# A change to a kernel

A Trainium2 kernel in raw Bass for eight cores. Each change is traced through the code before it is run; then its result is given, and at the end why.

## The inputs

From the reference program:

~~~python
kernel_name = 'mk_seq_preln_d1_jaxref_1024_7fe36c'
def setup_inputs(seed: int = 0):
    np.random.seed(seed)
    _w = jnp.asarray
    def _L0_attn_setup():
        import jax, jax.numpy as jnp
        import numpy as np
        C_EXP = 8.0
        key = jax.random.key(seed)
        k1, k2, k3, k4 = jax.random.split(key, 4)
        B, T, D = (8, 4096, 1024)
        x = jax.random.normal(k1, (B, T, D), dtype=jnp.float32)
        W_r = jax.random.normal(k2, (D, D), dtype=jnp.float32) * (1.0 / np.sqrt(D))
        W_i = jax.random.normal(k3, (D, D), dtype=jnp.float32) * (1.0 / np.sqrt(D))
        lambd = jax.random.normal(k4, (D,), dtype=jnp.float32)
        return {'x': x, 'W_r': W_r, 'W_i': W_i, 'lambd': lambd}
    _L0_attn_in = _L0_attn_setup()
    def _L0_ffn_setup():
        import jax, jax.numpy as jnp
        import numpy as np
        EPS = 1e-06
        LN_EPS = 1e-05
        def _absmean_core(W):
            gamma = jnp.mean(jnp.abs(W)) + EPS
            Ws = W / gamma
            Wq = jnp.sign(Ws) * jnp.minimum(jnp.round(jnp.abs(Ws)), 1.0)
            return (Wq, gamma)
        @jax.custom_vjp
        def absmean(W):
            return _absmean_core(W)[0]
        def _absmean_fwd(W):
            Wq, gamma = _absmean_core(W)
            return (Wq, gamma)
        def _absmean_bwd(gamma, g):
            return (g / gamma,)
        absmean.defvjp(_absmean_fwd, _absmean_bwd)
        def layernorm(x, w, b, eps=LN_EPS):
            mu = jnp.mean(x, axis=-1, keepdims=True)
            var = jnp.mean((x - mu) ** 2, axis=-1, keepdims=True)
            return (x - mu) * jax.lax.rsqrt(var + eps) * w + b
        key = jax.random.key(seed)
        k1, k2, k3 = jax.random.split(key, 3)
        d, h = (1024, 4096)
        B, T = (8, 2048)
        return {'x': jax.random.normal(k1, (B, T, d), jnp.float32), 'W_fc': jax.random.normal(k2, (h, d), jnp.float32), 'ln_w': jnp.ones((h,), jnp.float32), 'ln_b': jnp.zeros((h,), jnp.float32), 'W_proj': jax.random.normal(k3, (d, h), jnp.float32)}
    _L0_ffn_in = _L0_ffn_setup()
    _d = {
        "L0_attn_x": _L0_attn_in["x"],
        "L0_attn_W_r": _L0_attn_in["W_r"],
        "L0_attn_W_i": _L0_attn_in["W_i"],
        "L0_attn_lambd": _L0_attn_in["lambd"],
        "L0_ffn_W_fc": _L0_ffn_in["W_fc"],
        "L0_ffn_ln_w": _L0_ffn_in["ln_w"],
        "L0_ffn_ln_b": _L0_ffn_in["ln_b"],
        "L0_ffn_W_proj": _L0_ffn_in["W_proj"],
    }
    _x0 = _d["L0_attn_x"]
    _d["L0_attn_x"] = jax.random.normal(jax.random.fold_in(jax.random.key(seed), 1), (16, 2048, 1024), dtype=_x0.dtype)
    del _x0
    return _d
~~~

## The kernel

This version passes the check below. Parts that the changes do not touch are left out, as marked.

~~~python
import numpy as np
from contextlib import ExitStack
import concourse.bass as bass
import concourse.mybir as mybir
from concourse.bass_utils import run_bass_kernel_spmd
F32 = mybir.dt.float32
BF16 = mybir.dt.bfloat16
FP8 = mybir.dt.float8e4
I8 = mybir.dt.int8
AF = mybir.ActivationFunctionType
ALU = mybir.AluOpType
AXX = mybir.AxisListType.X
D = 1024
ND = 8
H = 4096
NH = 32
T = 512
NSUP = 8
EPS = 1e-5
QEPS = 1e-6
FC_PLACE = ("F0 G0 Q0 P0 F1 P1 P2 X0 F2 P3 X1 G1 F3 P4 X2 P5 "
            "F4 G2 P6 P7 F5 X3 L0 G3 F6 L1 R0 G4 F7 G5 G6 G7").split()
ABS_DVE = (3, 4, 5, 6, 7, 8, 9, 10, 11, 14, 16, 23, 27, 31)
def fc_steps():
    steps, loaded, summed, asked = [], 0, 0, {}
    free = set()
    def load(h):
        nonlocal loaded
        while loaded < NH and loaded % 8 in free:
            free.discard(loaded % 8)
            asked[loaded] = h
            loaded += 1
    nxt = 0
    for h in range(-1, NH):
        quant, sums = [], []
        upto = 4 if h < 0 else min(NH, 4 + -(-3 * (h + 1) // 2))
        while nxt < upto:
            quant.append(nxt)
            if FC_PLACE[nxt][0] == "P":
                free.add(int(FC_PLACE[nxt][1]))
                load(max(h, 0))
            nxt += 1
        todo = 0 if h < 0 or h == 20 else NH if h == 30 else 2
        while todo and summed in asked and asked[summed] + (1 if h == 30 else 4) <= h:
            n = summed
            on_dve = n % 3 != 2 if n < 9 else n % 4 == 3 and h < 22
            sums.append((n, "vector" if on_dve else "scalar"))
            free.add(n % 8)
            summed += 1
            load(h)
            todo -= 1
        steps.append((quant, sums))
    assert summed == NH and nxt == NH
    return steps
STEPS = fc_steps()
WP_SUMS = [s for _, sums in STEPS for s in sums]
def wp_of(n):
    return 8 + n if n < 24 else n - 24
def reload_slots():
    rot = [f"P{s}" for s in range(2, 8)] + ["A0", "A1", "Q0"]
    turn = {"A0": -3, "A1": -2, "Q0": -1}
    had = {f"P{s}": s for s in range(8)}
    slot, before = {}, {}
    for i in range(8, NH):
        z = min((z for z in rot if z[0] != "P" or 4 * int(z[1]) > i), key=lambda z: turn.get(z, int(z[1])))
        slot[i], before[i] = z, had.get(z)
        turn[z], had[z] = 100 + i, i
    return slot, before
RELOAD, RELOAD_BEFORE = reload_slots()
QB_ORDER = (3, 0, 1, 2)
def n_qa_fc(h):
    return h // 4 + 1 if h % 4 == 3 else h - h // 4 + 1
def n_qa_wp(i):
    return 8 + i // 4 + 1 if i % 4 == 3 else 24 + i - i // 4 + 1
def n_qb_wp(i):
    return NH + 4 * (i // 4) + QB_ORDER.index(i % 4) + 1
def n_abs_fc(h):
    return sum((j in ABS_DVE) == (h in ABS_DVE) for j in range(h + 1))
def n_abs_wp(n):
    eng = WP_SUMS[n][1]
    first = len(ABS_DVE) if eng == "vector" else NH - len(ABS_DVE)
    return first + sum(e == eng for _, e in WP_SUMS[:n + 1])
def n_st(k, which, c):
    return 8 * which + c + 1 if k == 0 else 16 + which * 4 + c // 2 + 1
def n_prep(k, which, c):
    return (2 * k + which) * 8 + c + 1
def n_add(k, c):
    return 7 * (k - 2) + max(c, 1)
def n_ln1(k, c):
    return (1, 2, 3, 3, 4, 4, 5, 5)[c] if k == 0 else 5 + (k - 1) * 8 + c + 1
def n_ln2(k, c):
    return c // 2 + 1 if k == 0 else 4 + (k - 1) * 8 + c + 1
def build_nc():
    nc = bass.Bass("TRN2", target_bir_lowering=False, detect_race_conditions=True)
    es = ExitStack()
    Xd = nc.dram_tensor("x", [NSUP, 128, ND * T], F32, kind="ExternalInput")
    WR = nc.dram_tensor("wr", [ND, 128, D], F32, kind="ExternalInput")
    WI = nc.dram_tensor("wi", [ND, 128, D], F32, kind="ExternalInput")
    WFC = nc.dram_tensor("wfc", [NH, 128, D], F32, kind="ExternalInput")
    WP = nc.dram_tensor("wp", [NH, 128, D], F32, kind="ExternalInput")
    LAM = nc.dram_tensor("lam", [128, ND], F32, kind="ExternalInput")
    LNW = nc.dram_tensor("lnw", [128, NH], F32, kind="ExternalInput")
    LNB = nc.dram_tensor("lnb", [128, NH], F32, kind="ExternalInput")
    Yd = nc.dram_tensor("y", [NSUP, 128, ND * T], F32, kind="ExternalOutput")
    sb = lambda name, shape, dt: es.enter_context(nc.sbuf_tensor(name, shape, dt))
    wr_q = sb("wr_q", [128, ND * D], BF16)
    wi_q = sb("wi_q", [128, ND * D], BF16)
    wfc_f = sb("wfc_f", [128, 8 * D], F32)
    wp_f = sb("wp_f", [128, 8 * D], F32)
    g_f = sb("g_f", [128, 8 * D], F32)
    xb = [sb("xb0", [128, ND * T], F32), sb("xb1", [128, ND * T], F32)]
    ln_f = [sb("ln0", [128, 2 * D], F32), sb("ln1", [128, 2 * D], F32)]
    t_a = sb("t_a", [128, 2 * T], F32)
    t_q = sb("t_q", [128, 2 * T], F32)
    rs_t = sb("rs_t", [128, T], F32)
    mb_t = sb("mb_t", [128, T], F32)
    r3_t = sb("r3_t", [128, 2 * T], F32)
    stx = sb("stx", [128, 2 * T], BF16)
    stq = sb("stq", [128, 2 * T], BF16)
# ... lines 120 to 132 left out
    acc = sb("acc", [128, 2 * NH], F32)
    thr = sb("thr", [128, 4], F32)
    cst = sb("cst", [128, 3], F32)
    gp = es.enter_context(nc.psum_tensor("gp", [128, 4 * T], F32))
    yp = es.enter_context(nc.psum_tensor("yp", [128, 2 * T], F32))
    pY = [yp[:, 0:T], yp[:, T:2 * T]]
    pS = es.enter_context(nc.psum_tensor("pS", [128, T], F32))
    pQ = es.enter_context(nc.psum_tensor("pQ", [128, T], F32))
# ... lines 141 to 147 left out
    stx_8 = stx[:, :].bitcast(I8)
    qi_place = [qi[:, 0:D], qi[:, D:2 * D], stx_8[:, 0:D], stx_8[:, D:2 * D]]
    ch = lambda buf, c: buf[:, c * T:(c + 1) * T]
    bank = lambda b: gp[:, b * T:(b + 1) * T]
    two = lambda ap: ap.rearrange("p (a t) -> p a t", a=2)
    both = lambda r: r[:, :].unsqueeze(1).to_broadcast([128, 2, T])
    regions = {"F": wfc_f, "P": wp_f, "G": g_f, "X": xb[1], "A": ln_f[0], "L": ln_f[1], "Q": gsq_f, "R": r3_t}
    def place(name):
        n = int(name[1])
        return regions[name[0]][:, n * D:(n + 1) * D]
    sem = lambda name: es.enter_context(nc.semaphore(name))
    d_x = [[sem(f"d_x{k}{c}") for c in range(ND)] for k in range(2)]
    d_lam, d_lnw, d_lnb = sem("d_lam"), sem("d_lnw"), sem("d_lnb")
    d_wr = [sem(f"d_wr{e}") for e in range(ND)]
    d_wi = [sem(f"d_wi{e}") for e in range(ND)]
    d_pl = {z: sem("d_" + z) for z in FC_PLACE}
    d_re = {z: sem("d_r" + z) for z in dict.fromkeys(RELOAD.values())}
    d_y = [sem(f"d_y{d}") for d in range(ND)]
    p_st, p_st3 = sem("p_st"), sem("p_st3")
    p_bc = [None, sem("p_bc1"), sem("p_bc2"), sem("p_bc3")]
    p_gate, p_fc, p_y, p_tot, p_cw = sem("p_gate"), sem("p_fc"), sem("p_y"), sem("p_tot"), sem("p_cw")
    a_step, a_clam, a_sq = sem("a_step"), sem("a_clam"), sem("a_sq")
    a_s = [None, sem("a_s1"), sem("a_s2")]
    a_hi = [None, sem("a_hi1"), sem("a_hi2")]
    a_so = [None, sem("a_so1"), sem("a_so2"), sem("a_so3")]
    a_m2 = [None, sem("a_m21"), sem("a_m22"), sem("a_m23")]
    a_mb = [None, sem("a_mb1"), sem("a_mb2"), sem("a_mb3")]
    a_rs = [None, sem("a_rs1"), sem("a_rs2"), sem("a_rs3")]
    a_gr, a_a, a_a2, a_l3, a_e5 = sem("a_gr"), sem("a_a"), sem("a_a2"), sem("a_l3"), sem("a_e5")
    a_gelu, a_gs, a_abs, a_qa = sem("a_gelu"), sem("a_gs"), sem("a_abs"), sem("a_qa")
    v_step, v_one, v_lnwb, v_cp = sem("v_step"), sem("v_one"), sem("v_lnwb"), sem("v_cp")
    v_var = [None, sem("v_var1"), sem("v_var2"), sem("v_var3")]
    v_mix = [None, sem("v_mix1"), sem("v_mix2"), sem("v_mix3")]
    v_ln1, v_ln2 = sem("v_ln1"), sem("v_ln2")
    v_sx = [None, sem("v_sx1"), sem("v_sx2")]
    v_ss = [None, sem("v_ss1"), sem("v_ss2")]
    v_lo = [None, sem("v_lo1"), sem("v_lo2")]
    v_q, v_qm, v_scan, v_x1 = sem("v_q"), sem("v_qm"), sem("v_scan"), sem("v_x1")
    v_gs, v_sc, v_ev0, v_ev = sem("v_gs"), sem("v_sc"), sem("v_ev0"), sem("v_ev")
    v_abs, v_inv, v_qa, v_qb, v_cwo, v_cw = (sem("v_abs"), sem("v_inv"), sem("v_qa"), sem("v_qb"),
                                             sem("v_cwo"), sem("v_cw"))
    sum_x = [None, ch(t_a, 0), rs_t[:, :]]
    sum_s = [None, ch(t_a, 1), mb_t[:, :]]
    sq_at = [None, [ch(t_q, 0), ch(t_q, 1)], [stx[:, :].bitcast(F32), stq[:, :].bitcast(F32)]]
    def x_landed(E, k, c):
        if k < 2:
            E.wait_ge(d_x[k][c & ~1], 16)
        else:
            E.wait_ge(d_x[k % 2][c], 16 * (k // 2 + (c % 2 == 0)))
    def abs_done(E, h):
        E.wait_ge(v_abs if h in ABS_DVE else a_abs, n_abs_fc(h))
    def qa_fc_done(E, h):
        E.wait_ge(v_qa if h % 4 == 3 else a_qa, n_qa_fc(h))
    def qa_wp_done(E, i):
        E.wait_ge(v_qa if i % 4 == 3 else a_qa, n_qa_wp(i))
    def wp_abs_done(E, n):
        E.wait_ge(v_abs if WP_SUMS[n][1] == "vector" else a_abs, n_abs_wp(n))
    wp_landed_value = lambda n: 32 + 16 * (n // 8)
    CW_AT = {3: (0, 1), 5: (1, 4)}
    of_s = lambda k, which: 2.0 if k < 2 else 1.0
    of_q = lambda k, which: 16 if k < 2 else 1
    halves = lambda row: row[:, :].bitcast(BF16)
    late = lambda k: 8 if k == 0 else 0
    def half_norms(h0):
        left, out = 2 * ND, {}
        for h in range(h0, NH - 1):
            out[h] = -(-left // (NH - 1 - h))
            left -= out[h]
        assert left == 0
        return out
    def sync(E):
        for c in range(0, ND, 2):
            E.dma_start(xb[0][:, c * T:(c + 2) * T], Xd[0, :, c * T:(c + 2) * T]).then_inc(d_x[0][c], 16)
        E.dma_start(lam_pp[:, :], LAM[:, :]).then_inc(d_lam, 16)
        E.dma_start(lnw_pp[:, :], LNW[:, :]).then_inc(d_lnw, 16)
        E.dma_start(lnb_pp[:, :], LNB[:, :]).then_inc(d_lnb, 16)
        E.wait_ge(d_wi[1], 16)
        for h in range(NH):
            E.dma_start(place(FC_PLACE[h]), WFC[h, :, :]).then_inc(d_pl[FC_PLACE[h]], 16)
        loaded, free = 0, set()
        def wp_load(n):
            E.dma_start(place(f"P{n % 8}"), WP[wp_of(n), :, :]).then_inc(d_pl[f"P{n % 8}"], 16)
        for quant, sums in STEPS:
            for h in quant:
                z = FC_PLACE[h]
                if z[0] == "X":
                    c = 2 * int(z[1])
                    qa_fc_done(E, h)
                    E.dma_start(xb[1][:, c * T:(c + 2) * T], Xd[1, :, c * T:(c + 2) * T]).then_inc(d_x[1][c], 16)
                if z[0] == "P":
                    free.add(int(z[1]))
                    while loaded < 8 and loaded in free:
                        qa_fc_done(E, FC_PLACE.index(f"P{loaded}"))
                        wp_load(loaded)
                        loaded += 1
            for n, _ in sums:
                if n < 24:
                    wp_abs_done(E, n)
                    wp_load(n + 8)
        for k in range(NSUP):
# ... lines 248 to 256 left out
    def gpsimd(E):
# ... lines 258 to 261 left out
        for i in range(8, NH):
            z = RELOAD[i]
            if RELOAD_BEFORE[i] is not None:
                qa_wp_done(E, RELOAD_BEFORE[i])
            elif z == "Q0":
                E.wait_ge(p_st3, 8)
            else:
                E.wait_ge(p_fc, NH)
            E.dma_start(place(z), WP[i, :, :]).then_inc(d_re[z], 16)
    def tensor(E):
        def gates_mm(k, e):
            q = e % 2
            for half, wq in ((0, wr_q), (1, wi_q)):
# ... lines 275 to 281 left out
                for d in range(ND):
                    if e == 0 and half == 0:
                        E.wait_ge(v_ln1, n_ln1(k, d))
                    m = E.matmul(bank(b), wq[:, e * D + d * 128:e * D + (d + 1) * 128], ch(ln[k % 2], d),
                                 start=(d == 0), stop=(d == ND - 1))
                    if half == 1 and d == ND - 1:
                        m.then_inc(p_gate, 1)
        def fc_group(k, h):
            b = h % 4
            if k == 0:
                E.wait_ge(v_qb, h + 1)
            if h >= 4:
                E.wait_ge(a_gelu, k * NH + h - 3)
# ... lines 295 to 303 left out
        def stat_pair(k, which, c, buf):
            E.wait_ge(a_sq, n_prep(k, which, c + 1))
            for first, src in ((0, stx), (64, stq)):
                for j in range(2):
                    m, one = ch(src, j), ones_bf
                    if first == 0:
                        m, one = ch(xb[k % 2], c + j), ones_f
                    mm = E.matmul(buf[first + 32 * j:first + 32 * j + 32, :], one[:, 0:32], m,
                                  start=(c == 0), stop=(c == ND - 2))
                    if first and j:
                        mm.then_inc(p_st, 1)
        def stat_full(c):
            E.wait_ge(a_sq, n_prep(0, 1, c))
            E.matmul(pS[:, :], ones_f[:, :], ch(xb[0], c), start=(c == 0), stop=(c == ND - 1))
            E.matmul(pQ[:, :], ones_bf[:, :], ch(stq, c % 2), start=(c == 0), stop=(c == ND - 1)).then_inc(p_st, 1)
        def spread(n, src, bS, bQ):
            parts = ch(halves(src), 1)
            E.matmul(bS[:, :], ones_bf[0:64, :], parts[0:64, :], start=True, stop=True)
            E.matmul(bQ[:, :], ones_bf[64:128, :], parts[64:128, :], start=True, stop=True).then_inc(p_bc[n], 1)
        def gather(k, which, bS, bQ):
            for b, src, n in ((bS, stx, 1), (bQ, stq, 2)):
                E.wait_ge(a_hi[which], 2 * (k - 2) + n)
                E.wait_ge(v_lo[which], 2 * (k - 2) + n)
                for j in range(2):
                    m = E.matmul(b[:, :], ones_bf[:, :], ch(src, j), start=(j == 0), stop=(j == 1))
            m.then_inc(p_bc[which], 1)
        def stat3(k, b):
# ... lines 331 to 336 left out
            for n in (0, 2):
                for first, src in ((0, lambda j: ch(g_sb, 4 * b + j)), (64, lambda j: ch(gsq, j))):
                    for j in (n, n + 1):
                        at = first + 32 * (j - n)
                        m = E.matmul(pS[at:at + 32, :], ones_bf[:, 0:32], src(j),
                                     start=(b == 0 and j < 2), stop=(b == NH // 4 - 1 and j >= 2))
                        if first and j == 3:
                            m.then_inc(p_st3, 1)
        def total(n):
            E.matmul(pY[0][:, 0:NH], ones_f[:, :], acc[:, n * NH:(n + 1) * NH], start=True, stop=True).then_inc(p_tot, 1)
        def feed(k):
            for h in range(NH):
                fc_group(k, h)
                if h >= 4 and h % 4 == 0:
                    stat3(k, h // 4 - 1)
                if k == 0 and h == 30:
                    for eng in ("scalar", "vector"):
                        wp_abs_done(E, max(n for n, s in enumerate(WP_SUMS) if s[1] == eng))
                    E.wait_ge(a_mb[1], 2)
                    total(1)
                n = h - late(k)
                if k == 0:
                    if n in (2, 4, 6, 8):
                        if n == 2:
                            E.wait_ge(v_inv, 1)
                        stat_pair(1, 0, n - 2, pY[0])
                    if n == 9:
                        E.wait_ge(v_mix[1], 1)
                        spread(1, rs_t, pY[0], pY[1])
                elif k + 1 < NSUP and n == 9:
                    E.wait_ge(v_ev0, k * ND)
                    gather(k + 1, 1, pY[0], pY[1])
        def y_part(k, d, kh0, kh1):
            b = d % 2
            if kh0 == 0:
# ... lines 372 to 381 left out
                if k == 0:
                    E.wait_ge(v_qb, NH + 4 * d + 4)
            for kh in range(kh0, kh1):
                if d == 0:
# ... lines 386 to 390 left out
        def half(k, n):
            y_part(k, n // 2, n % 2 * 16, n % 2 * 16 + 16)
        def cw_mm(d0, d1):
            if d0 == 0:
                E.wait_ge(v_var[3], 1)
                E.wait_ge(v_lnwb, 2)
            else:
                E.wait_ge(v_cwo, 1 if d0 == 1 else 2)
            for d in range(d0, d1):
                E.wait_ge(v_qb, NH + 4 * d + 4)
                for kh in range(NH):
                    m = E.matmul(pQ[:, 4 * d:4 * d + 4], wp_q[:, (d * NH + kh) * 128:(d * NH + kh + 1) * 128],
                                 lnwb[:, 4 * kh:4 * kh + 4], start=(kh == 0), stop=(kh == NH - 1))
            m.then_inc(p_cw, 1)
        def spread3(k):
            E.wait_ge(v_mix[3], k + 1)
            E.wait_ge(v_var[2], k + 1)
            spread(3, rs3_t, pS, pQ)
# ... lines 409 to 424 left out
        for k in range(1, NSUP):
            for e in range(ND):
# ... lines 427 to 433 left out
                else:
                    half(k - 1, e - 1 if k > 1 else e - 2)
                    if k == 1 and e in CW_AT:
                        cw_mm(*CW_AT[e])
                if k == 1 and e in (4, 6):
                    if e == 4:
                        E.wait_ge(a_mb[3], k)
# ... lines 441 to 472 left out
    def scalar(E):
        steps = 0
        def stepped():
            E.wait_ge(a_step, steps)
        def prep(k, which, c):
            sl = c % 2
            if which == 0:
                x_landed(E, k, c)
            else:
                E.wait_ge(v_x1, k * ND + c + 1)
            if k or which or c >= 2:
                before = (k, which, c - 2) if c >= 2 else (k, 0, ND - 2 + sl) if which else (k - 1, 1, ND - 2 + sl)
                E.wait_ge(p_st, n_st(*before))
            E.activation(ch(stq, sl), ch(xb[k % 2], c), AF.Square).then_inc(a_sq, 1)
        def square(k, which, c):
            if which == 1:
                if c == 0:
                    E.wait_ge(v_x1, k * ND)
                x_landed(E, k, c)
            else:
                E.wait_ge(v_x1, k * ND + c + 1)
                if c == 0:
                    E.wait_ge(p_bc[1], k)
            if c >= 2:
                E.wait_ge(v_ss[which], n_add(k, c - 2))
            E.activation(sq_at[which][c % 2], ch(xb[k % 2], c), AF.Square).then_inc(a_s[which], 1)
        def rounded_sums(k, which):
            E.wait_ge(v_sx[which], n_add(k, 7))
            if which == 2:
                E.wait_ge(v_ss[2], n_add(k, 6))
            else:
                E.wait_ge(p_bc[2], k - 1)
            E.activation(ch(stx, 0), sum_x[which], AF.Copy).then_inc(a_hi[which], 1)
            E.wait_ge(v_ss[which], n_add(k, 7))
            E.activation(ch(stq, 0), sum_s[which], AF.Copy).then_inc(a_hi[which], 1)
        def sums_out(n, buf, dst):
            E.activation(ch(halves(dst), 0), buf[:, :], AF.Copy).then_inc(a_so[n], 1)
        def row_mean(n, bS, size, RS, MB, of):
            E.activation(RS[:, :], bS[:, :], AF.Square, scale=of / size).then_inc(a_m2[n], 1)
            E.activation(MB[:, :], bS[:, :], AF.Copy, scale=-of / size).then_inc(a_mb[n], 1)
        def row_rs(n, count, RS):
            nonlocal steps
            E.wait_ge(v_var[n], count)
            E.activation(RS[:, :], RS[:, :], AF.Ln, bias=cst[:, 0:1]).then_inc(a_step, 1)
            steps += 1
            stepped()
            E.activation(RS[:, :], RS[:, :], AF.Exp, scale=-0.5).then_inc(a_rs[n], 1)
        def table_for(func):
            E.activation(cst[:, 1:2], cst[:, 0:1], func)
        def act_1(k, e):
            nonlocal steps
            pair = gp[:, 2 * (e % 2) * T:(2 * (e % 2) + 2) * T]
            E.wait_ge(p_gate, k * ND + e + 1)
            E.activation(pair, pair, AF.Exp, scale=-1.0).then_inc(a_step, 1)
            steps += 1
            return steps
        def act_2(k, e, first):
            nonlocal steps
# ... lines 531 to 545 left out
        def e5(k, e):
            E.wait_ge(v_qm, k * ND + e + 1)
            E.activation(ch(t_q, e % 2), ch(t_q, e % 2), AF.Exp).then_inc(a_e5, 1)
        def l3(k, e):
            if k:
                E.wait_ge(a_a2, (k - 1) * ND + e + 1)
                E.activation(ch(t_q, e % 2), ch(t_q, e % 2), AF.Ln, scale=-1.0, bias=1.0).then_inc(a_l3, 1)
            else:
                E.wait_ge(v_q, e + 1)
                E.activation(ch(t_q, e % 2), ch(t_q, e % 2), AF.Ln, bias=1.0).then_inc(a_l3, 1)
        def gate_step(k, e, mid):
            first = act_1(k, e)
            mid()
            if e:
                e5(k, e - 1)
            act_2(k, e, first)
            if e >= 2:
                second_sums(k, e - 2)
            l3(k, e)
        def second_sums(k, c):
            if k < 2:
                prep(k, 1, c)
            else:
                square(k, 2, c)
        def gate_tail(k):
            e5(k, 7)
            second_sums(k, 6)
            second_sums(k, 7)
        absn = 0
        def sum_abs(src, col, junk):
            nonlocal absn
            E.activation(junk, src, AF.Abs, accum_out=acc[:, col:col + 1]).then_inc(a_abs, 1)
            absn += 1
        def fc_abs(h, junk):
            E.wait_ge(d_pl[FC_PLACE[h]], 16)
            if junk is None:
                if absn:
                    E.wait_ge(a_abs, absn)
                sum_abs(place(FC_PLACE[h]), h, yp[:, :])
            else:
                E.wait_ge(a_abs, absn - 1)
                sum_abs(place(FC_PLACE[h]), h, junk)
        def scaled(src, sl, col, before):
            if before > 0:
                E.wait_ge(v_qb, before)
            E.activation(qi_place[sl], src, AF.Copy, scale=thr[:, col + 1:col + 2]).then_inc(a_qa, 1)
        def fc_scaled(h):
            E.wait_ge(d_pl[FC_PLACE[h]], 16)
            scaled(place(FC_PLACE[h]), h % 4, 0, h - 3)
        def wp_scaled(i):
            if i < 8:
                E.wait_ge(d_pl[f"P{i}"], 80)
                src = place(f"P{i}")
            else:
                z = RELOAD[i]
                E.wait_ge(d_re[z], 16 * sum(RELOAD[j] == z for j in range(8, i + 1)))
                src = place(z)
            scaled(src, i % 4, 2, n_qb_wp(i - 4) if i >= 4 else 28 + i + 1)
        def wp_step(n):
            for i in range(4 * n, 4 * n + 3):
                wp_scaled(i)
        junked = []
        def wp_abs(n):
            s, i = n % 8, wp_of(n)
            E.wait_ge(d_pl[f"P{s}"], wp_landed_value(n))
            if i >= 8:
                sum_abs(place(f"P{s}"), NH + i, place(f"P{s}"))
            else:
                if len(junked) >= 2:
                    E.wait_ge(a_abs, junked[-2])
                sum_abs(place(f"P{s}"), NH + i, (t_a, t_q)[len(junked) % 2][:, :])
                junked.append(absn)
        def feed(k):
            table_for(AF.Gelu)
            if k and k + 1 < NSUP:
                for c in range(2):
                    square(k + 1, 1, c)
            for h in range(NH):
                if k == 0:
                    quant, sums = STEPS[h + 1]
                    for j in quant:
                        if j % 4 != 3:
                            fc_scaled(j)
                    if h % 4 == 0:
                        qa_fc_done(E, FC_PLACE.index(f"G{h // 4}"))
                    for n, eng in sums:
                        if eng == "scalar":
                            wp_abs(n)
                E.wait_ge(p_fc, k * NH + h + 1)
                if h == 0 and k:
                    E.wait_ge(p_y, k * ND)
                E.activation(ch(g_sb, h), bank(h % 4), AF.Gelu).then_inc(a_gelu, 1)
                if k and h % 2:
                    E.wait_ge(a_gelu, k * NH + h + 1)
                    E.wait_ge(p_st3, (k * NH + h) // 4)
                    E.activation(ch(gsq, h % 4), ch(g_sb, h), AF.Square).then_inc(a_gs, 1)
                n = h - late(k)
                if k + 1 < NSUP:
                    if k == 0 and 0 <= n < ND:
                        prep(1, 0, n)
                    if k and 2 <= n < ND:
                        square(k + 1, 1, n)
                    if n == 8:
                        if k == 0:
                            E.wait_ge(p_st, n_st(1, 0, 6))
                            E.wait_ge(v_ln2, n_ln2(k, 7))
                            sums_out(1, pY[0], rs_t)
                        else:
                            rounded_sums(k + 1, 1)
                    if n == 10:
                        E.wait_ge(p_bc[1], k + 1)
                        E.wait_ge(v_ln2, n_ln2(k, 7))
                        row_mean(1, pY[0], D, rs_t, mb_t, of_s(k + 1, 1))
                    if n == 11:
                        row_rs(1, k + 2, rs_t)
        E.wait_ge(d_lam, 16)
        E.wait_ge(v_one, 1)
        E.activation(lnmc[:, :], lam_pp[:, :], AF.Exp, scale=-1.0).then_inc(a_step, 1)
        steps += 1
        stepped()
        E.activation(lnmc[:, :], lnmc[:, :], AF.Ln, bias=1.0).then_inc(a_step, 1)
        steps += 1
        stepped()
        E.activation(lnmc[:, :], lnmc[:, :], AF.Ln, scale=8.0).then_inc(a_clam, 1)
        for c in range(ND):
            prep(0, 0, c)
        E.wait_ge(a_clam, 1)
        E.wait_ge(p_st, n_st(0, 0, 7))
        row_mean(1, pY[0], D, rs_t, mb_t, 1.0)
        row_rs(1, 1, rs_t)
        E.wait_ge(a_mb[1], 1)
        E.wait_ge(v_var[1], 1)
        for h in range(3):
            fc_abs(h, None)
        for e in range(ND):
            gate_step(0, e, lambda: None)
        e5(0, 7)
        prep(0, 1, 6)
        for h in (12, 13):
            fc_abs(h, None)
        prep(0, 1, 7)
        E.wait_ge(p_st, n_st(0, 1, 7))
        E.wait_ge(v_ln1, n_ln1(0, 7))
        row_mean(2, pS, D, rs_t, mb_t, 32.0)
        fc_abs(15, None)
        row_rs(2, 1, rs_t)
        fc_abs(17, None)
        E.wait_ge(v_x1, ND)
        for h in (*range(18, 23), *range(24, 27), *range(28, 31)):
            fc_abs(h, (t_q, t_a)[absn % 2][:, :])
        E.wait_ge(a_abs, absn)
        E.wait_ge(v_inv, 1)
        for j in STEPS[0][0]:
            if j % 4 != 3:
                fc_scaled(j)
        feed(0)
        E.wait_ge(v_inv, 2)
        wp_step(0)
        for k in range(1, NSUP):
            def mid(e):
                if e == 0:
                    E.wait_ge(p_st3, k * 8)
                    if k == 1:
                        qa_fc_done(E, FC_PLACE.index("R0"))
                    else:
                        E.wait_ge(v_ev, (k - 1) * ND)
                    sums_out(3, pS, rs3_t)
                if e == 1:
                    E.wait_ge(p_bc[3], k)
                    row_mean(3, pS, H, rs3_t, rm3_t, 1.0 / 16)
                    row_rs(3, k, rs3_t)
                if k == 1 and e < 7:
                    wp_step(e + 1)
            if k == 1:
                E.wait_ge(a_abs, absn)
            table_for(AF.Exp)
            for e in range(ND):
                gate_step(k, e, lambda: mid(e))
            gate_tail(k)
            if k == 1:
                E.wait_ge(p_st, n_st(k, 1, 6))
                E.wait_ge(v_ln1, n_ln1(k, 7))
                sums_out(2, pS, rs_t)
            else:
                rounded_sums(k, 2)
            E.wait_ge(p_bc[2], k)
            row_mean(2, pS, D, rs_t, mb_t, of_s(k, 2))
            row_rs(2, k + 1, rs_t)
            if k == 1:
                E.wait_ge(v_qb, 2 * NH)
            feed(k)
        table_for(AF.Exp)
        E.wait_ge(p_st3, NSUP * 8)
        E.wait_ge(v_ev, (NSUP - 1) * ND)
        sums_out(3, pS, rs3_t)
        E.wait_ge(p_bc[3], NSUP)
        row_mean(3, pS, H, rs3_t, rm3_t, 1.0 / 16)
        row_rs(3, NSUP, rs3_t)
    def vector(E):
        steps = 0
        slots = 0
        def stepped():
            E.wait_ge(v_step, steps)
        def step(ins):
            nonlocal steps
            ins.then_inc(v_step, 1)
            steps += 1
        def tmp_slot():
            nonlocal slots
            slots += 1
            return ch(tmp, slots % 2)
        def variance(n, count, bQ, size, RS):
            E.wait_ge(a_m2[n], count)
            E.scalar_tensor_tensor(RS[:, :], bQ[:, :], 1.0 / size, RS[:, :], ALU.mult, ALU.subtract).then_inc(v_var[n], 1)
        def add_x(k, which, c):
            src = xb[k % 2]
            if which == 1:
                if c == 1:
# ... lines 764 to 770 left out
            if c > 1:
                E.wait_ge(v_sx[which], n_add(k, c - 1))
            E.tensor_tensor(sum_x[which], ch(src, 0) if c == 1 else sum_x[which], ch(src, c), ALU.add
                            ).then_inc(v_sx[which], 1)
        def add_s(k, which, c):
            E.wait_ge(a_s[which], (k - 2) * ND + c + 1)
            if c > 1:
                E.wait_ge(v_ss[which], n_add(k, c - 1))
            E.tensor_tensor(sum_s[which], sq_at[which][0] if c == 1 else sum_s[which], sq_at[which][c % 2], ALU.add
                            ).then_inc(v_ss[which], 1)
        def remainder(k, which, n):
            E.wait_ge(a_hi[which], 2 * (k - 2) + n + 1)
            full, at = ((sum_x, stx), (sum_s, stq))[n]
            E.tensor_tensor(ch(at, 1), full[which], ch(at, 0), ALU.subtract).then_inc(v_lo[which], 1)
        def mixed(n, count, buf, dst):
            E.wait_ge(a_so[n], count)
            E.scalar_tensor_tensor(ch(halves(dst), 1), ch(halves(dst), 0), cst[:, 2:3], buf[:, :], ALU.mult, ALU.add
                                   ).then_inc(v_mix[n], 1)
        def row_mb(n, count, RS, MB):
            E.wait_ge(a_rs[n], count)
            E.wait_ge(a_mb[n], count)
            step(E.tensor_tensor(MB[:, :], MB[:, :], RS[:, :], ALU.mult))
            stepped()
        def norm_first(k, c):
            tt = tmp_slot()
            step(E.tensor_tensor(tt, ch(xb[k % 2], c), rs_t[:, :], ALU.mult))
            return tt, steps
        def norm_second(k, c, tt, at, done):
            E.wait_ge(v_step, at)
            E.tensor_tensor(ch(ln[k % 2], c), tt, mb_t[:, :], ALU.add).then_inc(done, 1)
        def norm(k, c, done):
            norm_second(k, c, *norm_first(k, c), done)
        def norm_pair(k, c, done, count):
            src, out = xb[k % 2][:, c * T:(c + 2) * T], ln[k % 2][:, c * T:(c + 2) * T]
            if count:
                E.wait_ge(done, count)
            step(E.tensor_tensor(two(tmp[:, :]), two(src), both(rs_t), ALU.mult))
            stepped()
            E.tensor_tensor(two(out), two(tmp[:, :]), both(mb_t), ALU.add).then_inc(done, 1)
        def g_q(e):
            q = e % 2
            E.wait_ge(a_a, e + 1)
            if e >= 2:
                E.wait_ge(v_x1, e - 1)
            E.scalar_tensor_tensor(ch(t_q, q), ch(t_a, q), -1.0, ch(t_a, q), ALU.mult, ALU.mult).then_inc(v_q, 1)
        def g_qm(k, e):
            q = e % 2
            E.wait_ge(a_l3, k * ND + e + 1)
            E.scalar_tensor_tensor(ch(t_q, q), ch(t_q, q), 0.5, bank(2 * q + 1), ALU.mult, ALU.subtract).then_inc(v_qm, 1)
        def g_scan(k, e):
            q = e % 2
            E.wait_ge(a_a, k * ND + e + 1)
            E.wait_ge(a_e5, k * ND + e + 1)
            step(E.tensor_tensor(ch(t_q, q), ch(t_q, q), ch(ln[k % 2], e), ALU.mult))
            stepped()
            init = 0.0 if k % 4 == 0 else carry[:, e:e + 1]
            E.tensor_tensor_scan(ch(t_q, q), ch(t_a, q), ch(t_q, q), init, ALU.mult, ALU.add).then_inc(v_scan, 1)
        def g_x1(k, e):
            q = e % 2
            E.wait_ge(v_scan, k * ND + e + 1)
            E.tensor_copy(carry[:, e:e + 1], t_q[:, q * T + T - 1:q * T + T])
            E.tensor_tensor(ch(xb[k % 2], e), ch(xb[k % 2], e), ch(t_q, q), ALU.add).then_inc(v_x1, 1)
        def gate_step(k, e):
            if e:
                g_scan(k, e - 1)
            if k == 0:
                g_q(e)
            if e:
                g_x1(k, e - 1)
            g_qm(k, e)
        def gsquare(k, h):
            E.wait_ge(a_gelu, k * NH + h + 1)
            if k * NH + h >= 4:
                E.wait_ge(p_st3, (k * NH + h) // 4)
            if k == 0 and h == 0:
                qa_fc_done(E, FC_PLACE.index("Q0"))
            E.tensor_tensor(ch(gsq, h % 4), ch(g_sb, h), ch(g_sb, h), ALU.mult).then_inc(v_gs, 1)
        def gscale(k, h):
            if h % 4 == 0:
                E.wait_ge(p_st3, k * 8 + h // 4 + 1)
            E.tensor_scalar_mul(ch(g_sb, h), ch(g_sb, h), lnw_pp[:, h:h + 1]).then_inc(v_sc, 1)
        def evac_first(k, d):
            tt = tmp_slot()
            E.wait_ge(p_y, k * ND + d + 1)
            E.tensor_tensor(tt, pY[d % 2][:, :], rs3_t[:, :], ALU.mult).then_inc(v_ev0, 1)
            return tt
        def evac(k, d):
            evac_rest(k, d, evac_first(k, d))
        def evac_rest(k, d, tt):
            E.wait_ge(v_ev0, k * ND + d + 1)
            if k == 0:
                E.wait_ge(v_cw, 1 if d < 1 else 2 if d < 4 else 3)
            step(E.scalar_tensor_tensor(tt, rm3_t[:, :], cws[:, 2 * d:2 * d + 1], tt, ALU.mult, ALU.add))
            stepped()
            E.scalar_tensor_tensor(ch(xb[k % 2], d), tt, cws[:, 2 * d + 1:2 * d + 2], ch(xb[k % 2], d),
                                   ALU.add, ALU.add).then_inc(v_ev, 1)
        def inverse(n):
            col = 2 * n
            E.wait_ge(p_tot, n + 1)
            step(E.tensor_reduce(thr[:, col:col + 1], pY[0][:, 0:NH], AXX, ALU.add))
            stepped()
            step(E.tensor_scalar(thr[:, col:col + 1], thr[:, col:col + 1], 32.0 / (H * D), QEPS, ALU.mult, ALU.add))
            stepped()
            E.reciprocal(thr[:, col + 1:col + 2], thr[:, col:col + 1]).then_inc(v_inv, 1)
            E.wait_ge(v_inv, n + 1)
        def sum_abs(src, col):
            E.tensor_reduce(acc[:, col:col + 1], src, AXX, ALU.add, apply_absolute_value=True).then_inc(v_abs, 1)
        def fc_abs(h):
            E.wait_ge(d_pl[FC_PLACE[h]], 16)
            sum_abs(place(FC_PLACE[h]), h)
        def rounded(sl, dst):
            E.tensor_scalar(dst, qi_place[sl], 1.0, -1.0, ALU.min, ALU.max, saturate=False).then_inc(v_qb, 1)
        def fc_quant(h):
            if h % 4 == 3:
                if h >= 4:
                    E.wait_ge(v_qb, h - 3)
                E.wait_ge(d_pl[FC_PLACE[h]], 16)
                E.tensor_scalar_mul(qi_place[h % 4], place(FC_PLACE[h]), thr[:, 1:2]).then_inc(v_qa, 1)
            qa_fc_done(E, h)
            rounded(h % 4, wfc_q[:, h * D:(h + 1) * D])
        def wp_step(n):
            i = 4 * n + 3
            E.wait_ge(v_qb, n_qb_wp(i - 4) if n else 28 + i + 1)
            if i < 8:
                E.wait_ge(d_pl[f"P{i}"], 80)
                src = place(f"P{i}")
            else:
                z = RELOAD[i]
                E.wait_ge(d_re[z], 16 * sum(RELOAD[j] == z for j in range(8, i + 1)))
                src = place(z)
            E.tensor_scalar_mul(qi_place[3], src, thr[:, 3:4]).then_inc(v_qa, 1)
            for j in QB_ORDER:
                if j == 3:
                    qa_wp_done(E, 4 * n - 2 if n else 0)
                qa_wp_done(E, 4 * n + j)
                rounded(j, wp_q[:, (4 * n + j) * D:(4 * n + j + 1) * D])
        def cw_out(n, d0, d1):
            E.wait_ge(p_cw, n)
            E.tensor_copy(cw[:, 4 * d0:4 * d1], pQ[:, 4 * d0:4 * d1]).then_inc(v_cwo, 1)
            E.wait_ge(v_cwo, n)
            v = cw[:, 4 * d0:4 * d1].rearrange("p (a two) -> p a two", two=2)
            E.tensor_tensor(cws[:, 2 * d0:2 * d1], v[:, :, 0], v[:, :, 1], ALU.add).then_inc(v_cw, 1)
        def feed(k):
            fill = half_norms(14 + late(k)) if k + 1 < NSUP else {}
            at, open_ = 0, None
            for h in range(NH):
                if k == 0:
                    quant, sums = STEPS[h + 1]
                    for j in quant:
                        fc_quant(j)
                    for n, eng in sums:
                        if eng == "vector":
                            E.wait_ge(d_pl[f"P{n % 8}"], wp_landed_value(n))
                            sum_abs(place(f"P{n % 8}"), NH + wp_of(n))
                    if h == 30:
                        inverse(1)
                if k == 0 and h - late(k) == 9:
                    mixed(1, k + 1, pY[0], rs_t)
                if k and k + 1 < NSUP:
                    if 1 <= h < ND:
                        add_x(k + 1, 1, h)
                    if 2 <= h <= ND:
                        add_s(k + 1, 1, h - 1)
                    if h == 9:
                        remainder(k + 1, 1, 0)
                        remainder(k + 1, 1, 1)
                if k == 0 or h % 2 == 0:
                    gsquare(k, h)
                if h >= 4:
                    gscale(k, h - 4)
                n = h - late(k)
                if k + 1 < NSUP:
                    if n == 10:
                        E.wait_ge(p_bc[1], k + 1)
                        variance(1, k + 2, pY[1], of_q(k + 1, 1) * D, rs_t)
                    if n == 13:
                        row_mb(1, k + 2, rs_t, mb_t)
                    for _ in range(fill.get(h, 0)):
                        c = at // 2
                        if at % 2 == 0:
                            if k == 0 and c % 4 == 0:
                                qa_fc_done(E, FC_PLACE.index(f"L{c // 4}"))
                            x_landed(E, k + 1, c)
                            open_ = norm_first(k + 1, c)
                        else:
                            norm_second(k + 1, c, *open_, v_ln1)
                        at += 1
# ... lines 958 to 967 left out
        lnwb_v = lnwb[:, :].rearrange("p (c four) -> p c four", four=4)
        for j, src in ((0, lnw_pp), (2, lnb_pp)):
            step(E.tensor_copy(lnwb_v[:, :, j], src[:, :]))
            stepped()
            E.tensor_tensor(lnwb_v[:, :, j + 1], src[:, :], lnwb_v[:, :, j], ALU.subtract).then_inc(v_lnwb, 1)
        for c in range(ND):
            x_landed(E, 0, c)
# ... lines 975 to 1004 left out
        for k in range(1, NSUP):
            tt = None
            for e in range(ND):
                if k == 1 and e in (4, 6):
                    evac(0, (e - 4) // 2)
                if e == 0:
# ... lines 1011 to 1013 left out
                if e == 1:
                    E.wait_ge(p_bc[3], k)
                    variance(3, k, pQ, 16 * H, rs3_t)
                    row_mb(3, k, rs3_t, rm3_t)
                if k == 1 and e < 7:
                    wp_step(e + 1)
                gate_step(k, e)
                if k == 1 and e in CW_AT:
                    cw_out(1 if e == 3 else 2, *CW_AT[e])
                if k > 1:
                    if e in (3, 5):
                        evac(k - 1, (e - 3) // 2)
                    if e == 7:
                        tt = evac_first(k - 1, 2)
                    if e >= 2:
                        add_x(k, 2, e - 1)
                    if e >= 3:
                        add_s(k, 2, e - 2)
            if k == 1:
                evac(0, 2)
                cw_out(3, 4, 8)
            if k == 1:
                g_scan(k, 7)
                g_x1(k, 7)
                evac(k - 1, 3)
                mixed(2, k, pS, rs_t)
            else:
                g_scan(k, 7)
                g_x1(k, 7)
                evac_rest(k - 1, 2, tt)
                add_x(k, 2, 7)
                add_s(k, 2, 6)
                add_s(k, 2, 7)
                tt = evac_first(k - 1, 3)
                remainder(k, 2, 0)
                remainder(k, 2, 1)
                evac_rest(k - 1, 3, tt)
            E.wait_ge(p_bc[2], k)
            variance(2, k + 1, pQ, of_q(k, 2) * D, rs_t)
            evac(k - 1, 4)
            row_mb(2, k + 1, rs_t, mb_t)
            for c in range(5):
                norm(k, c, v_ln2)
            evac(k - 1, 5)
            if k == 1:
                E.wait_ge(a_qa, 48)
                E.wait_ge(v_qa, 16)
            for c in range(5, ND):
                norm(k, c, v_ln2)
            evac(k - 1, 6)
            evac(k - 1, 7)
            feed(k)
        k = NSUP - 1
        for h in range(NH - 4, NH):
            gscale(k, h)
        mixed(3, NSUP, pS, rs3_t)
        E.wait_ge(p_bc[3], NSUP)
        variance(3, NSUP, pQ, 16 * H, rs3_t)
        row_mb(3, NSUP, rs3_t, rm3_t)
        for d in range(ND):
            evac(k, d)
    with nc.Block() as blk:
        blk.sync(sync)
        blk.tensor(tensor)
        blk.vector(vector)
        blk.scalar(scalar)
        blk.gpsimd(gpsimd)
    es.close()
    return nc
_NC_CACHE = None
def kernel(L0_attn_x, L0_attn_W_r, L0_attn_W_i, L0_attn_lambd,
           L0_ffn_W_fc, L0_ffn_ln_w, L0_ffn_ln_b, L0_ffn_W_proj):
    global _NC_CACHE
    f32 = lambda a: np.asarray(a, dtype=np.float32)
    x = f32(L0_attn_x).reshape(16, 4, T, ND, 128).transpose(0, 1, 4, 3, 2)
    x = np.ascontiguousarray(x).reshape(16 * 4, 128, ND * T)
    tiles = lambda w, m, c: np.ascontiguousarray(
        f32(w).reshape(m, 128, c, 128).transpose(0, 3, 2, 1))
    wr = tiles(L0_attn_W_r, ND, ND).reshape(ND, 128, D)
    wi = tiles(L0_attn_W_i, ND, ND).reshape(ND, 128, D)
    wfc = tiles(L0_ffn_W_fc, NH, ND).reshape(NH, 128, D)
    wp = tiles(L0_ffn_W_proj, ND, NH).reshape(ND, 128, 4, 8, 128).transpose(0, 2, 1, 3, 4)
    wp = np.ascontiguousarray(wp).reshape(NH, 128, D)
    lam = np.ascontiguousarray(f32(L0_attn_lambd).reshape(ND, 128).T)
    lnw = np.ascontiguousarray(f32(L0_ffn_ln_w).reshape(NH, 128).T)
    lnb = np.ascontiguousarray(f32(L0_ffn_ln_b).reshape(NH, 128).T)
    if _NC_CACHE is None:
        _NC_CACHE = build_nc()
    nc = _NC_CACHE
    in_maps = []
    for c in range(8):
        in_maps.append({
# ... lines 1106 to 1111 left out
    y = y.reshape(16, 4, 128, ND, T).transpose(0, 1, 4, 3, 2).reshape(16, 4 * T, D)
    return np.ascontiguousarray(y, dtype=np.float32)
~~~

## The check

Each version is built for the chip and then run in the instruction-level simulator with its race detector on. The run must end, and the outputs must be finite and agree with the reference within bounds. A version can fail by a data race, a semaphore race, a deadlock, NaN or inf, wrong values, a read of memory that it has not written, or a refusal by the build. The simulator fills memory that was never written with NaN and refuses most reads of bytes that still belong to an earlier tile.

## Change 1, to the kernel above

~~~diff
--- before.py
+++ after.py
@@ -67,11 +67,16 @@
         turn[z], had[z] = 100 + i, i
     return slot, before
 RELOAD, RELOAD_BEFORE = reload_slots()
-QB_ORDER = (3, 0, 1, 2)
+QB_ORDER = (1, 3, 0, 2)
+def fc_on_vector(h):
+    return h % 4 == 3 or h >= 16 and h % 4 == 1
+def wp_on_vector(i):
+    return i % 2 == 1
 def n_qa_fc(h):
-    return h // 4 + 1 if h % 4 == 3 else h - h // 4 + 1
+    return sum(fc_on_vector(j) == fc_on_vector(h) for j in range(h + 1))
 def n_qa_wp(i):
-    return 8 + i // 4 + 1 if i % 4 == 3 else 24 + i - i // 4 + 1
+    before = sum(fc_on_vector(h) == wp_on_vector(i) for h in range(NH))
+    return before + i // 2 + 1
 def n_qb_wp(i):
     return NH + 4 * (i // 4) + QB_ORDER.index(i % 4) + 1
 def n_abs_fc(h):
@@ -197,9 +202,9 @@
     def abs_done(E, h):
         E.wait_ge(v_abs if h in ABS_DVE else a_abs, n_abs_fc(h))
     def qa_fc_done(E, h):
-        E.wait_ge(v_qa if h % 4 == 3 else a_qa, n_qa_fc(h))
+        E.wait_ge(v_qa if fc_on_vector(h) else a_qa, n_qa_fc(h))
     def qa_wp_done(E, i):
-        E.wait_ge(v_qa if i % 4 == 3 else a_qa, n_qa_wp(i))
+        E.wait_ge(v_qa if wp_on_vector(i) else a_qa, n_qa_wp(i))
     def wp_abs_done(E, n):
         E.wait_ge(v_abs if WP_SUMS[n][1] == "vector" else a_abs, n_abs_wp(n))
     wp_landed_value = lambda n: 32 + 16 * (n // 8)
@@ -602,7 +607,7 @@
                 src = place(z)
             scaled(src, i % 4, 2, n_qb_wp(i - 4) if i >= 4 else 28 + i + 1)
         def wp_step(n):
-            for i in range(4 * n, 4 * n + 3):
+            for i in (4 * n, 4 * n + 2):
                 wp_scaled(i)
         junked = []
         def wp_abs(n):
@@ -624,7 +629,7 @@
                 if k == 0:
                     quant, sums = STEPS[h + 1]
                     for j in quant:
-                        if j % 4 != 3:
+                        if not fc_on_vector(j):
                             fc_scaled(j)
                     if h % 4 == 0:
                         qa_fc_done(E, FC_PLACE.index(f"G{h // 4}"))
@@ -696,7 +701,7 @@
         E.wait_ge(a_abs, absn)
         E.wait_ge(v_inv, 1)
         for j in STEPS[0][0]:
-            if j % 4 != 3:
+            if not fc_on_vector(j):
                 fc_scaled(j)
         feed(0)
         E.wait_ge(v_inv, 2)
@@ -881,7 +886,7 @@
         def rounded(sl, dst):
             E.tensor_scalar(dst, qi_place[sl], 1.0, -1.0, ALU.min, ALU.max, saturate=False).then_inc(v_qb, 1)
         def fc_quant(h):
-            if h % 4 == 3:
+            if fc_on_vector(h):
                 if h >= 4:
                     E.wait_ge(v_qb, h - 3)
                 E.wait_ge(d_pl[FC_PLACE[h]], 16)
@@ -889,18 +894,18 @@
             qa_fc_done(E, h)
             rounded(h % 4, wfc_q[:, h * D:(h + 1) * D])
         def wp_step(n):
-            i = 4 * n + 3
-            E.wait_ge(v_qb, n_qb_wp(i - 4) if n else 28 + i + 1)
-            if i < 8:
-                E.wait_ge(d_pl[f"P{i}"], 80)
-                src = place(f"P{i}")
-            else:
-                z = RELOAD[i]
-                E.wait_ge(d_re[z], 16 * sum(RELOAD[j] == z for j in range(8, i + 1)))
-                src = place(z)
-            E.tensor_scalar_mul(qi_place[3], src, thr[:, 3:4]).then_inc(v_qa, 1)
+            for i in (4 * n + 1, 4 * n + 3):
+                E.wait_ge(v_qb, n_qb_wp(i - 4) if n else 28 + i + 1)
+                if i < 8:
+                    E.wait_ge(d_pl[f"P{i}"], 80)
+                    src = place(f"P{i}")
+                else:
+                    z = RELOAD[i]
+                    E.wait_ge(d_re[z], 16 * sum(RELOAD[j] == z for j in range(8, i + 1)))
+                    src = place(z)
+                E.tensor_scalar_mul(qi_place[i % 4], src, thr[:, 3:4]).then_inc(v_qa, 1)
             for j in QB_ORDER:
-                if j == 3:
+                if j == QB_ORDER[0]:
                     qa_wp_done(E, 4 * n - 2 if n else 0)
                 qa_wp_done(E, 4 * n + j)
                 rounded(j, wp_q[:, (4 * n + j) * D:(4 * n + j + 1) * D])
@@ -1056,8 +1061,8 @@
                 norm(k, c, v_ln2)
             evac(k - 1, 5)
             if k == 1:
-                E.wait_ge(a_qa, 48)
-                E.wait_ge(v_qa, 16)
+                qa_wp_done(E, 30)
+                qa_wp_done(E, 31)
             for c in range(5, ND):
                 norm(k, c, v_ln2)
             evac(k - 1, 6)
~~~

### Trace

1. The diff in order.
 - `QB_ORDER` becomes (1, 3, 0, 2). New `fc_on_vector` and `wp_on_vector`; `n_qa_fc` and `n_qa_wp` are recounted (`a_qa`, `v_qa`).
 - `qa_fc_done` and `qa_wp_done` choose their semaphore through the predicates.
 - scalar `wp_step` does chunks 4n and 4n+2 only.
 - scalar `feed` and the `STEPS[0]` loop skip chunks that `fc_on_vector` names.
 - vector `fc_quant` scales those chunks itself, into `qi_place[h % 4]`.
 - vector `wp_step` scales 4n+1 and 4n+3; its first-round guard moves to `QB_ORDER[0]`.
 - the constants 48 and 16 become `qa_wp_done` of 30 and 31.

2. Counts for fc. `fc_on_vector` holds for 3, 7, 11, 15, 17, 19, 21, 23, 25, 27, 29, 31: twelve chunks, leaving twenty on scalar. Vector issues in h order, so chunk 3 gives `v_qa` 1, chunk 17 gives 5, chunk 21 gives 7, chunk 31 gives 12. `n_qa_fc` gives the same numbers. Scalar's 0, 1, 2, 4 give 1, 2, 3, 4, and 30 gives 20. Each semaphore has one incrementing engine in this path, and the count matches its issue order.

3. Counts for wp. For even i the base is 20: i=0 gives 21, i=30 gives 36. For odd i the base is 12: i=1 gives 13, i=3 gives 14, i=31 gives 28. Scalar issues 0, 2, 4, ...; vector issues 1, 3, 5, .... The old 48 was 24+24 and the old 16 was 8+8; the new 36 and 28 are likewise the totals 20+16 and 12+16. The replaced wait still covers every scale.

4. Is a staging slot overwritten before its rounding has read it? At fc chunk 17, vector waits `v_qb` 14, the rounding of 13 in slot 1. At wp i=1 it waits 28+1+1 = 30, the rounding of chunk 29; i=3 waits 32. Scalar i=0 waits 29 and i=2 waits 31. For n=3: i=13 waits `n_qb_wp(9)` = 32+8+0+1 = 41, i=15 waits 42, scalar i=12 waits 43, i=14 waits 44. Vector rounds 1, 3, 0, 2, so those values mean exactly those slots. At n=7, i=29 waits 57 and i=31 waits 58. No slot is reused early.

5. Does a read of fresh staging data have a wait? `qa_fc_done(E, h)` precedes `rounded` for a vector-scaled chunk too, and `qa_wp_done(E, 4 * n + j)` precedes each wp rounding. This matters, since the Trainium skill's Vector page says the pipeline drain does not make a same-engine read after write safe. The wait on `v_qa` does.

6. Who refills the places vector now reads? FC_PLACE[17] is G2, [21] X3, [25] L1, [29] G5.
 - G2 and G5 become gelu outputs: scalar at h=8 and h=20 calls `qa_fc_done` for them, now on `v_qa` 5 and 11.
 - X3 is refilled by sync after `qa_fc_done(E, 21)`, `v_qa` 7.
 - L1 is overwritten by vector's norms after `qa_fc_done` at c=4.
 Each landing is awaited by `E.wait_ge(d_pl[FC_PLACE[h]], 16)` on vector. All helpers follow the predicate, so all these waits moved together.

7. Can scalar's wait on G2 lock up? STEPS at h=8 reaches 4+ceil(13.5) = 18, so chunk 17 is quantised in vector's h=8 body, before `gsquare(0, 8)` needs `a_gelu` 9. What vector needs there is gelu 7 and scalar's chunk 16, which scalar issues before its G2 wait. For G5 at h=20, chunk 29 falls in step h=16, where the limit is 30. No cycle.

8. The allocation lines of `wfc_q` and `wp_q` are left out. The rule `4 * int(z[1]) > i` and the first-round wait suggest that step n writes its outputs over place P_n, so this is tested. P_n may hold chunk n or a reload below 4n. Scalar reads below 4n end with 4n-2, which is awaited first. Vector reads, 4n-3 and 4n-1 included, were awaited by `qa_wp_done` in step n-1. For n=0, chunk 0 is awaited before the first write, now j=1. For n=7, P7 last held chunk 25, now a vector read, awaited in step 6. If F places lie under `wfc_q` likewise, their chunks 0, 4, ..., 28 remain scalar and are awaited before rounding 4s. Either layout is covered.

9. Reloads. By hand, 8, 9, 10 go to A0, A1, Q0; 11 to 15 to P3 to P7; 16, 17, 18 to A0, A1, Q0; 19, 20, 21 to P5, P6, P7; 22, 23, 24 to A0, A1, Q0; 25 to P7; then A0, A1, Q0, A0, A1, Q0. Predecessors at the end: 29 after 26, 30 after 27, 31 after 28. gpsimd waits for the predecessor's scale through `qa_wp_done`, so chunk 13 in P5 awaits chunk 5 on `v_qa` 15. A reader of A0 for chunk 29 waits 16*5 = 80 on `d_rA0`; each earlier load's reader precedes the next load, so no increments mix.

10. Does scaling two chunks before any rounding make a cycle? At n=7 vector blocks at 31 until load 31, which needs scalar's 28. Scalar's 28 needs `n_qb_wp(24)` = 59, the third rounding of step 6, already issued. Load 30 needs chunk 27 from step 6. In step 2, loads 8 to 10 have no wp predecessor and 11 needs chunk 3. In step 5, loads 20 to 23 need 14 to 17. Nothing needs a rounding of the step it blocks.

11. First wp sources: vector waits `d_pl` 80 for P1, P3, P5, P7, which is one fc load and four wp loads. `thr[:, 3:4]` and `thr[:, 1:2]` are vector's own results, and `inverse` ends by waiting on `v_inv`.

12. Consumers of weights wait for whole groups, `NH + 4 * d + 4`, so the new order inside a group is invisible to them; scalar's `2 * NH` likewise. The new `tensor_scalar_mul` uses the operand kinds of the existing one, fp32 to int8 in SBUF with a [128,1] scalar, only in slot 1 of `qi`. The printed rounding clamps the result as before.

13. Partly left-out functions (gpsimd, sync, y_part and vector's opening) may hold other waits; nothing printed depends on a stale count. No fault is found. The riskiest access is vector's early write of `wp_q[4n+1]` against P_n, closed by the waits on 4n-2 and step n-1's `qa_wp_done`. The forecast is a pass.

Verdict before the run: it passes the check (chance of passing: 90 in 100).

### Result

The version passed the check. It also gave the right result on a Trainium2 chip.

## Why change 1 passed

A near version failed with a data race:

~~~text
RaceCondition: Single-core race (core 0)
WRITE(wp_f) without proper synchronization with prior op READ(wp_f) which is DVE instruction #255, but this WRITE is only synchronized with DVE instructions through #254. The current op is SDMA packets on SWDGE queue 0 (qPoolDynamic) engines 0,1,2,3,4,5,6,7,8,9,10,11,12,13,14,15 (#21 on engine 0).
[cut]
~~~

From that version to this one:

~~~diff
--- before.py
+++ after.py
@@ -68,5 +68,5 @@
     return slot, before
 RELOAD, RELOAD_BEFORE = reload_slots()
-QB_ORDER = (3, 1, 0, 2)
+QB_ORDER = (1, 3, 0, 2)
 def fc_on_vector(h):
     return h % 4 == 3 or h >= 16 and h % 4 == 1
@@ -895,5 +895,5 @@
             rounded(h % 4, wfc_q[:, h * D:(h + 1) * D])
         def wp_step(n):
-            for i in (4 * n + 3, 4 * n + 1):
+            for i in (4 * n + 1, 4 * n + 3):
                 E.wait_ge(v_qb, n_qb_wp(i - 4) if n else 28 + i + 1)
                 if i < 8:
@@ -906,5 +906,5 @@
                 E.tensor_scalar_mul(qi_place[i % 4], src, thr[:, 3:4]).then_inc(v_qa, 1)
             for j in QB_ORDER:
-                if j == 3:
+                if j == QB_ORDER[0]:
                     qa_wp_done(E, 4 * n - 2 if n else 0)
                 qa_wp_done(E, 4 * n + j)
~~~

The fragile place is the count behind each release of a source place for its reload. `n_qa_wp` returns `before + i // 2 + 1`, which, for an odd `i`, names chunk `i`'s own scale only if vector scales odd chunks in rising order. The line `for i in (4 * n + 1, 4 * n + 3):` gives that order: `v_qa` 13, 14, 15, 16 for chunks 1, 3, 5, 7.

The near version scaled `4 * n + 3` first. Chunk 7 then raised `v_qa` to 15, the value that `qa_wp_done` expects for chunk 5, and chunk 5 raised it to 16. In `gpsimd` the reload of chunk 13 into P5 waits for `RELOAD_BEFORE[13]`, chunk 5, so it could start after chunk 7's scale while chunk 5 was still being read. The message fits: the write to `wp_f` is ordered through DVE #254, and the unprotected read is #255, the next one. The message does not name the chunks; 13 over 5 is likely, with 19 over 13 and 25 over 21 exposed alike.

The rule comes from the code and the message: a semaphore value does not prove completion of what the engine issues after the increments that made it up. The `QB_ORDER` edits are consistent on both sides, because `n_qb_wp` is computed from that tuple. The near version on a chip: not run.

The trace in hindsight. Step 3 decided it: "vector issues 1, 3, 5" is what makes 13, 14 and so on true. Step 9 carried it to the reload, "chunk 13 in P5 awaits chunk 5 on `v_qa` 15", and 12 + 2 + 1 is 15. Step 13 ranked the `wp_q` write over P_n as the riskiest access; the near run shows the reload wait was the exposed one, and steps 3 and 9 had closed it. Step 8 rested on left-out allocation lines. The result settles its doubt for this version, and the lock-up questions of steps 7 and 10.

To carry over. When a change makes one engine issue several increments of a shared count per step, compare the engine's issue order with the order the count formula assumes, then check every other queue that uses an intermediate value to release a buffer.
